# A change to a kernel

A Trainium2 kernel in raw Bass for eight cores. Each change is traced through the code before it is run; then its result is given, and at the end why.

## The inputs

From the reference program:

~~~python
kernel_name = 'mk_adaln_d1_jaxref_r8_b117b3'
~~~

The reference program's inputs, by name, type and shape, before any split over the cores:

~~~text
L0_attn_input_states: float32 [4, 512, 512]
L0_attn_in_proj_w: float32 [18560, 512]
L0_attn_conv_w: float32 [10240, 1, 4]
L0_attn_conv_b: float32 [10240]
L0_attn_dt_bias: float32 [128]
L0_attn_A_log: float32 [128]
L0_attn_D: float32 [128]
L0_attn_norm_w: float32 [8192]
L0_attn_out_w: float32 [512, 8192]
L0_ffn_W_base: float32 [512, 512]
L0_ffn_b_base: float32 [512]
L0_ffn_W_router: float32 [8, 512]
L0_ffn_lora_A: float32 [8, 16, 512]
L0_ffn_lora_B: float32 [8, 512, 16]
L0_c: float32 [4, 512]
L0_wmod: float32 [512, 3072]
~~~

## The kernel

This version passes the check below. Parts that the changes do not touch are left out, as marked.

~~~python
from contextlib import ExitStack
import concourse.bass as bass
from concourse import mybir
F32 = mybir.dt.float32
F16 = mybir.dt.float16
BF16 = mybir.dt.bfloat16
U32 = mybir.dt.uint32
ALU = mybir.AluOpType
ACT = mybir.ActivationFunctionType
AX = mybir.AxisListType
P = 128
NCORES = 8
# ... lines 13 to 16 left out
PRE = PT * P
KT = D // P
H, HP, NS, NG = 128, 64, 128, 8
HG = H // NG
HH = HG // 2
CH = HH * HP
GC = 2 * CH
XB = GC // P
NA = XB + 2
# ... lines 26 to 33 left out
NT = NG * MT
# ... lines 35 to 50 left out
NPB = 3
# ... lines 52 to 79 left out
LAST_O = step_pieces(NT - 1)
# ... lines 81 to 84 left out
def build(nc, x_in, w_in, wdt_in, conv_in, small_in, d_in, nw_in,
          wb_in, bb_in, wlr_in, lb_in, c_in, cr_in, wmod_in, out):
    with ExitStack() as ctx:
        def sb(name, shape, dt=F32):
            return ctx.enter_context(nc.sbuf_tensor(name, shape, dt))
        def sem(name):
            return ctx.enter_context(nc.semaphore(name))
# ... lines 92 to 118 left out
        yin = sb("yin", [P, 2, CH])
# ... lines 120 to 128 left out
        cdec = sb("cdec", [P, H])
        dcol = sb("dcol", [P, H])
        conv_c = sb("conv_c", [P, NG * NA * 5])
        nw64 = sb("nw64", [P, NG * XB])
        sumsq = sb("sumsq", [P, 2, 2])
        rs_tmp = sb("rs_tmp", [P, 2])
        rstd = sb("rstd", [P, 2])
        neghalf = sb("neghalf", [P, PT + MT])
        small = sb("small", [P, 4])
        mod_sb = sb("mod_sb", [P, 6 * KT])
        mod_pre = sb("mod_pre", [P, 2 * KT])
        silu_c = sb("silu_c", [P, KT])
        c_sb = sb("c_sb", [P, KT])
        one = sb("one", [1, 1])
        bn = sb("bn", [P, 6])
        mv = sb("mv", [P, PT + MT, 2])
        ve = sb("ve", [P, PT + MT])
        lnr = sb("lnr", [P, PT + MT])
        iota8 = sb("iota8", [P, NE])
        rt = sb("rt", [P, 12, NE])
        rt_i = sb("rt_i", [P, NE], U32)
        xs = xall[:, 0:2, :].rearrange("p a n -> p (a n)").rearrange("p (t n) -> p t n", t=PT + MT)
        hm_space = xall[:, 4:6, :].rearrange("p a n -> p (a n)")
        hm = [hm_space[:, i * L:(i + 1) * L] for i in range(4)]
        ones = dec[:, 0, 0:PRE]
        wdt_raw = sg[:, 0, :]
# ... lines 155 to 160 stand in the diff
        wmod_sb = [w[:].rearrange("p a n -> p (a n)").bitcast(F32).rearrange("p (k n) -> p k n", k=KT) for w in (wo_hi, wo_lo)]
        f_big = wg_hi[:, 0, :, :, :].rearrange("p h k n -> p (h k n)").bitcast(F32)
        f_big2 = wg_lo[:, 0, :, :, :].rearrange("p h k n -> p (h k n)").bitcast(F32)
        f_wb = f_big[:, 0:KT * D].rearrange("p (k n) -> p k n", k=KT)
        f_wlr = f_big2[:, 0:KT * LR].rearrange("p (k n) -> p k n", k=KT)
        f_lb = f_big2[:, KT * LR:KT * LR + D]
        f_bb = f_big2[:, KT * LR + D:KT * LR + 2 * D]
        f_ga, f_gb = z[:, 0, :], z[:, 1, :]
        f_x = [z[:, 2 + i, :] for i in range(MT)]
        f_x1 = [xall[:, i, 0:D] for i in range(MT)]
        f_xn = [xall[:, i, D:2 * D] for i in range(MT)]
        f_hT = [xall[:, 2 + i, 0:D].rearrange("p (k n) -> p k n", k=KT) for i in range(MT)]
        f_o = [xall[:, 2 + i, D:2 * D] for i in range(MT)]
        f_hw = [BT[:, i, 0:P] for i in range(MT)]
        f_hwT = [BT[:, i, P:2 * P] for i in range(MT)]
        banks = [ctx.enter_context(nc.psum_tensor(f"bank{i}", [P, 512], F32)) for i in range(8)]
        proj = banks[0:NPB]
        xbank, gbank, sbank, ybank, obank = banks[NPB:8]
        ln_bank = (proj[0], proj[1], xbank, gbank)
        c_ld, cr_ld, wdt_ld, small_ld, conv_ld, nw_ld, d_ld = (sem(n) for n in ("c_ld", "cr_ld", "wdt_ld", "small_ld", "conv_ld", "nw_ld", "d_ld"))
        x_ld = [sem(f"x_ld{t}") for t in range(PT + MT)]
        wmod_ld = [[sem(f"wmod_ld{i}{h}") for h in "ab"] for i in range(2)]
        raw_ld = [sem(f"raw_ld{i}") for i in range(NR)]
        lo_done = [sem(f"lo_done{i}") for i in range(NR)]
        dec_ld = [sem(f"dec_ld{i}") for i in range(ND)]
        const_ready, silu_step, modps_done, modc_done, pre_ready, rows_done = (
            sem(n) for n in ("const_ready", "silu_step", "modps_done", "modc_done", "pre_ready", "rows_done"))
# ... lines 188 to 195 stand in the diff
            sem(n) for n in ("hi_done", "blk_done", "blk_free", "tap0_done", "tap_done", "xc_done"))
        tx_done, tx_free, tg_done, tg_free = (sem(n) for n in ("tx_done", "tx_free", "tg_done", "tg_free"))
        is_done, is_free, state_scaled, px_done = (sem(n) for n in ("is_done", "is_free", "state_scaled", "px_done"))
        arg_done, exp_done, s_done, shi_done, slo_done = (sem(n) for n in ("arg_done", "exp_done", "s_done", "shi_done", "slo_done"))
        xdt_done, xw_done, xhi_done, xlo_done, xd_done = (sem(n) for n in ("xdt_done", "xw_done", "xhi_done", "xlo_done", "xd_done"))
        intra_done, ysum_done, yall_done, sg_done, gm_done, sq_done = (
            sem(n) for n in ("intra_done", "ysum_done", "yall_done", "sg_done", "gm_done", "sq_done"))
        rs_step, rstd_done, gn_done, ghi_done, out_done, acc_done = (
            sem(n) for n in ("rs_step", "rstd_done", "gn_done", "ghi_done", "out_done", "acc_done"))
        fw_ld, fx_ld, fg_ld, out_st = (sem(n) for n in ("fw_ld", "fx_ld", "fg_ld", "out_st"))
        fxm_done, fx1_done, fbn_done, fmv_done, fve_done, flnr_done, fxn_done, fT_done, fh_done, fbb_done = (
            sem(n) for n in ("fxm_done", "fx1_done", "fbn_done", "fmv_done", "fve_done", "flnr_done", "fxn_done", "fT_done", "fh_done", "fbb_done"))
        flr_done, frt_step, fexp_done, fhw_done, fhwT_ps, fhwT_done, fo_ps, fom_done, fo_done = (
            sem(n) for n in ("flr_done", "frt_step", "fexp_done", "fhw_done", "fhwT_ps", "fhwT_done", "fo_ps", "fom_done", "fo_done"))
        blk = ctx.enter_context(nc.Block())
        def heads(ap, n):
            return ap.unsqueeze(2).to_broadcast([P, HH, n])
        def hview(ap, n):
            return ap.rearrange("p (h n) -> p h n", n=n)
        def half(ap, h):
            return hview(ap[:, h * CH:(h + 1) * CH], HP)
        def col(T, arr, h):
            return cols[:, T % MT, T // MT, arr, h * HH:(h + 1) * HH]
        def head_cols(v, g, h):
            return v[:, g * HG + h * HH:g * HG + (h + 1) * HH]
        def conv_w(g, j, k):
            o = (g * NA + j) * 5 + k
            return conv_c[:, o:o + 1]
# ... lines 224 to 255 left out
        def piece_parts(p):
# ... lines 257 to 265 left out
            for i in range(2):
                k = 2 * p[2] + i
                res.append((wo_hi[:, k, :], wo_lo[:, k, :], r[:, i * D:(i + 1) * D], nw64[:, p[1] * XB + k:p[1] * XB + k + 1]))
            return res
        def split_lo(dve, V, p):
            i = PIDX[p]
            dve.wait_ge(hi_done, i + 1)
            parts = piece_parts(p)
            for q, (hi, lo, r, scale) in enumerate(parts):
                ins = V.scalar_tensor_tensor(lo, r, scale, hi, op0=ALU.mult, op1=ALU.subtract)
                if q == len(parts) - 1:
                    ins.then_inc(lo_done[i % NR], 1)
        def scores_rest(eng, e, T, h):
            eng.wait_ge(shi_done, 2 * T + h + 1)
            e.tensor_tensor(s_lo[:, h, :], dec_buf(T, h), s_hi[:, h, :], ALU.subtract).then_inc(slo_done, 1)
# ... lines 281 to 286 left out
        def _(sp):
            def load_piece(p):
                i = PIDX[p]
                wait_pos(sp, lo_done[i % NR], i // NR)
                sp.dma_start(raw[:, i % NR, :], w_in[i]).then_inc(raw_ld[i % NR], 16)
            def load_dec(T, h):
                if T >= NT:
                    return
                if T == 0:
                    sp.wait_ge(cum_st, 16)
                u = 2 * T + h
                wait_pos(sp, slo_done, u - ND + 1)
                src = cum_dram.rearrange("m (g f h) i -> m g f (h i)", g=NG, f=2)[T % MT, T // MT, h, :]
                sp.dma_start(dec_buf(T, h), src.partition_broadcast(P)).then_inc(dec_ld[u % ND], 16)
            def load_wmod(n):
                if n in (2, 3):
                    sp.wait_ge(modc_done, n - 1)
                if n in (4, 5):
                    sp.wait_ge(modps_done, n - 3)
                src = wmod_in[n].rearrange("p (k n) -> p k n", k=KT)
                for k in range(0, KT, KT // 2):
                    sp.dma_start(wmod_sb[n % 2][:, k:k + KT // 2, :], src[:, k:k + KT // 2, :]).then_inc(wmod_ld[n % 2][2 * k // KT], 16)
            xv = x_in.rearrange("(t p) d -> p t d", p=P)
            for t in range(PT + MT):
                sp.dma_start(xs[:, t, :], xv[:, t, :]).then_inc(x_ld[t], 16)
            def decay_consts():
                sp.wait_ge(cols_done, 3)
                sp.dma_start(cdec_dram.rearrange("(o g h) -> o g h", o=1, g=NG), cols[P - 1:P, 0, :, 2, :]).then_inc(cdec_st, 16)
                sp.wait_ge(cdec_st, 16)
                sp.dma_start(cdec[:], cdec_dram.partition_broadcast(P)).then_inc(cdec_ld, 16)
            def gate_rows(T):
                if T != 1:
                    return
                sp.wait_ge(gate_step, 8)
                sp.dma_start(gate_dram.rearrange("(o i) d -> o i d", o=1), acc[0:1, :, :]).then_inc(gate_st, 16)
            def piece(T, i):
                q = step_pieces(T)
                if T < NT - 2 and (2 if T == 0 else 0) <= i < len(q):
                    load_piece(q[i])
            def last_pieces(T):
                if T != NT - 2:
                    return
                for p in step_pieces(NT - 1):
                    load_piece(p)
            def end_loads(T):
                if T != NT - 2:
                    return
                sp.wait_ge(blk_done, gate_pos(NT - 3, 1) + 1)
                for dst, src in ((f_wb, wb_in), (f_wlr, wlr_in), (f_lb, lb_in), (f_bb, bb_in.partition_broadcast(P))):
                    sp.dma_start(dst, src).then_inc(fw_ld, 16)
                sp.wait_ge(xc_done, NBLK)
                sp.wait_ge(tx_done, x_block(NBLK - 1) + 1)
                sp.wait_ge(gate_st, 16)
                for i, dst in enumerate((f_ga, f_gb)):
                    sp.dma_start(dst, gate_dram[i].partition_broadcast(P)).then_inc(fg_ld, 16)
                for i in range(MT):
                    sp.dma_start(f_x[i], x_in[PRE + i * P:PRE + (i + 1) * P, :]).then_inc(fx_ld, 16)
# ... lines 344 to 354 stand in the diff
                load_piece(PRO_PIECES[4])
                load_wmod(5)
                load_piece(PRO_PIECES[5])
                sp.dma_start(dcol[:], d_in.partition_broadcast(P)).then_inc(d_ld, 16)
                load_piece(PRO_PIECES[6])
                load_piece(PRO_PIECES[7])
                load_piece(PRO_PIECES[8])
                load_piece(PRO_PIECES[9])
                load_piece(PRO_PIECES[10])
                load_piece(PRO_PIECES[11])
                load_dec(0, 0)
                load_piece(step_pieces(0)[0])
                load_dec(0, 1)
                load_piece(step_pieces(0)[1])
                decay_consts()
            def step(T):
                gate_rows(T)
                load_dec(T + 1, 0)
                piece(T, 0)
                piece(T, 1)
                piece(T, 2)
                load_dec(T + 1, 1)
                piece(T, 3)
                piece(T, 4)
                piece(T, 5)
                piece(T, 6)
# ... lines 381 to 389 left out
            for i in range(MT):
                sp.wait_ge(fo_done, i + 1)
                sp.dma_start(out[i * P:(i + 1) * P, :], f_o[i]).then_inc(out_st, 16)
            sp.wait_ge(out_st, 16 * MT)
        @blk.tensor
        def _(pe):
            mm, tr = nc.tensor.matmul, nc.tensor.transpose
            def three(out_ap, pairs, n_k, parts=None):
                for k in range(n_k):
# ... lines 399 to 401 left out
                    mm(out_ap, ah, bh, start=(k == 0), stop=False)
                    mm(out_ap, ah, bl, start=False, stop=False)
                    last = mm(out_ap, al, bh, start=False, stop=(k == n_k - 1))
# ... lines 405 to 426 left out
            def scores(T):
# ... lines 428 to 432 left out
                mm(xbank[:, 0:P], BT[:, g % 2, PRE + m * P:PRE + (m + 1) * P], CT[:, g % 2, m * P:(m + 1) * P], start=True, stop=True).then_inc(tx_done, 1)
# ... lines 434 to 442 left out
            def out_half(T, h):
                if T < 0:
                    return
                pe.wait_ge(tg_free, 2 * T + h + 1)
                if h == 0:
                    wait_pos(pe, acc_done, T)
                    if T == 0:
                        pe.wait_ge(rows_done, 2)
                hb = XB // 2
                for k in range(h * hb, h * hb + hb):
                    if T % MT == 0 and k % 2 == 0:
                        wait_split(pe, ("o", T // MT, k // 2))
                    mm(obank[:, :], gT_hi[:, k, :], wo_hi[:, k, :], start=(k == 0), stop=False)
                    mm(obank[:, :], gT_hi[:, k, :], wo_lo[:, k, :], start=False, stop=False)
                    r = mm(obank[:, :], gT_lo[:, k, :], wo_hi[:, k, :], start=False, stop=(k == XB - 1))
                if h == 1:
                    r.then_inc(out_done, 1)
            def out_product(T):
                out_half(T, 0)
                out_half(T, 1)
            def is_bank(key):
                wait_pos(pe, is_free, ISPOS[key])
            def inter(T, h):
# ... lines 466 to 468 left out
                mm(sbank[:, :], CT[:, g % 2, m * P:(m + 1) * P], state[:, g % 2, h * CH:(h + 1) * CH], start=True, stop=True).then_inc(is_done, 1)
            def prefix_state(g, h):
# ... lines 471 to 478 left out
                for t in range(PT):
                    r = mm(sbank[:, :], Btok[:, g % 2, t, :], pre_x(t)[:, h * CH:(h + 1) * CH], start=(t == 0), stop=(t == PT - 1))
                r.then_inc(is_done, 1)
            def tile_state(g, h):
                is_bank(("st", g, h))
                pe.wait_ge(xw_done, 2 * g + h + 1)
                mm(sbank[:, :], Btok[:, g % 2, PT, :], xw[:, h, :], start=True, stop=True).then_inc(is_done, 1)
# ... lines 486 to 520 left out
                    g_transposes(T - 1, 0)
                if m == 1:
                    g_transposes(T - 1, 0)
                gate(T, 1)
                x_transposes(s + 2 - LAG)
                if m == 0:
                    tile_state(g, 0)
                if m == 0:
                    g_transposes(T - 1, 1)
                if m == 1:
                    g_transposes(T - 1, 1)
                project(s + 3)
                intra(T, 1)
                if m == 0:
                    tile_state(g, 1)
                else:
                    prefix_state(g + 1, 0)
                project(s + 4)
                x_transposes(s + 3 - LAG)
                out_product(T - 1)
                x_transposes(s + 4 - LAG)
            def modulation(n):
                if n == 2:
                    pe.wait_ge(silu_step, 2)
                wait_pos(pe, rows_done, n - 2)
                for i in range(2):
                    pe.wait_ge(wmod_ld[n % 2][i], 16 * (n // 2 + 1))
# ... lines 548 to 553 stand in the diff
                    pe.wait_ge(xn_done, PT + MT)
                for t in range(PT + MT):
                    r = tr(ln_bank[k][:, t * P:(t + 1) * P], xs[:, t, k * P:(k + 1) * P], ident[:])
# ... lines 557 to 562 stand in the diff
                pe.wait_ge(rows_done, 2)
                for m in range(MT):
                    for a, arr in enumerate((2, 0, 3, 1)):
                        r = tr((gbank, sbank)[m][:, a * P:(a + 1) * P], hm[arr][:, PRE + m * P:PRE + (m + 1) * P], ident[:])
                    r.then_inc(dtT_done, 1)
                for t in range(PT):
# ... lines 569 to 574 stand in the diff
                modulation(2)
                project(0)
                project(1)
                modulation(3)
                project(2)
                project(3)
                project(4)
                x_transposes(0)
                x_transposes(1)
                project(5)
                x_transposes(2)
                project(6)
                x_transposes(3)
                project(7)
                x_transposes(4)
                project(8)
                dt_transposes()
                x_transposes(5)
                project(9)
                x_transposes(6)
                project(10)
                x_transposes(7)
                project(11)
                x_transposes(8)
                x_transposes(9)
                scores(0)
            lead()
            pe.wait_ge(cols_done, 3)
# ... lines 603 to 610 left out
            def ffn_router(i):
# ... lines 612 to 616 left out
                for k in range(KT):
                    pe.wait_ge(fh_done, KT * i + k + 1)
                    r = mm((sbank, ybank)[i][:, 0:LR], f_hT[i][:, k, :], f_wlr[:, k, :], start=(k == 0), stop=(k == KT - 1))
                r.then_inc(flr_done, 1)
            def ffn_base(i):
                pe.wait_ge(sg_done, 2 * NT)
                pe.wait_ge(fh_done, KT * (i + 1))
                for k in range(KT):
                    mm(proj[i][:, :], f_hT[i][:, k, :], f_wb[:, k, :], start=(k == 0), stop=False)
# ... lines 626 to 630 left out
            def ffn_lora(i):
                pe.wait_ge(fhwT_done, i + 1)
                mm(proj[i][:, :], f_hwT[i], f_lb, start=False, stop=True).then_inc(fo_ps, 1)
            def tail():
                gate(NT - 2, 0)
                inter(NT - 2, 0)
                intra(NT - 2, 0)
                prefix_state(NG - 1, 1)
                scores(NT - 1)
                inter(NT - 2, 1)
                g_transposes(NT - 3, 0)
                gate(NT - 2, 1)
                tile_state(NG - 1, 0)
                g_transposes(NT - 3, 1)
                intra(NT - 2, 1)
                tile_state(NG - 1, 1)
                out_half(NT - 3, 0)
                out_half(NT - 3, 1)
                inter(NT - 1, 0)
                gate(NT - 1, 0)
                intra(NT - 1, 0)
                inter(NT - 1, 1)
                g_transposes(NT - 2, 0)
                gate(NT - 1, 1)
                g_transposes(NT - 2, 1)
                intra(NT - 1, 1)
                out_half(NT - 2, 0)
                out_half(NT - 2, 1)
                g_transposes(NT - 1, 0)
# ... lines 660 to 667 stand in the diff
                ffn_router(1)
                ffn_base(1)
                ffn_lora(0)
                ffn_turn(1)
                ffn_lora(1)
            for T in range(NT - MT):
                step(T)
            tail()
        @blk.scalar
        def _(act):
            A = nc.scalar.activation
            def split_hi(p):
                i = PIDX[p]
                act.wait_ge(raw_ld[i % NR], 16 * (i // NR + 1))
                if p[0] == "x":
                    q = p[1] * NPAIR + p[2]
                    if q >= NXP:
                        act.wait_ge(blk_done, PPOS[("A", 2 * (q - NXP) + 1)] + 1)
                elif p[0] == "g":
                    if p[1] >= 2:
                        act.wait_ge(blk_done, gate_pos(MT * (p[1] - 2) + MT - 1, p[2]) + 1)
                else:
                    if p[1] == 0:
                        act.wait_ge(modc_done, 4)
                    wait_pos(act, out_done, MT * p[1])
                    act.wait_ge(nw_ready, 1)
# ... lines 694 to 712 left out
            def silu(n):
# ... lines 714 to 723 left out
                A(dst, z[:, n % NZ, lo:w], ACT.Silu).then_inc(xc_done, 1)
# ... lines 725 to 746 left out
            def gate_silu(T, h):
# ... lines 748 to 750 left out
                A(sg[:, h, :], proj[pos % NPB][:, :], ACT.Silu, scale=1.0 / WS).then_inc(sg_done, 1)
# ... lines 752 to 763 left out
            def decay_arg(T, h):
                if T >= NT:
                    return
                if T == 0:
                    act.wait_ge(cols_done, 3)
# ... lines 769 to 775 left out
            def decay(T, h):
                if T >= NT:
                    return
                act.wait_ge(arg_done, 2 * T + h + 1)
                A(dec_buf(T, h), dec_buf(T, h), ACT.Exp, scale=-1.0).then_inc(exp_done, 1)
            def s_head(T, h):
                if T >= NT:
                    return
                u = 2 * T + h
                act.wait_ge(s_done, u + 1)
                wait_pos(act, intra_done, u - 1)
                A(s_hi[:, h, :], dec_buf(T, h), ACT.Copy).then_inc(shi_done, 1)
# ... lines 788 to 797 left out
            def step(T):
# ... lines 799 to 811 left out
                s_head(T, 1)
                tap0(s + 1)
                silu(s)
                norm(T - 1)
                x_evac(s + 1 - LAG)
                heads_of(1)
                gate_silu(T, 0)
                tap0(s + 2)
                gT_head(T - 1, 0)
                heads_of(2)
                heads_of(3)
                x_head(T + 1, 0)
                gT_head(T - 1, 1)
                x_evac(s + 2 - LAG)
                x_evac(s + 3 - LAG)
                tap0(s + 3)
                silu(s + 1)
                gate_silu(T, 1)
                silu(s + 2)
                heads_of(4)
                heads_of(5)
                squares(T, 0)
                heads_of(6)
                tap0(s + 4)
                silu(s + 3)
                decay(T + 1, 0)
                x_evac(s + 4 - LAG)
                decay_arg(T + 1, 1)
# ... lines 840 to 847 stand in the diff
                act.wait_ge(wdt_ld, 16)
                A(dtw_hi.rearrange("p k n -> p (k n)"), wdt_raw, ACT.Copy, scale=WS).then_inc(dtw_step, 1)
            def dt_a():
                act.wait_ge(small_ld, 16)
                A(small[:, 3:4], small[:, 1:2], ACT.Exp).then_inc(dtp, 1)
            def h_full(k):
                if k == 0:
                    act.wait_ge(pre_ready, 2)
                act.wait_ge(lnT_done, k + 1)
                A(z[:, k, 0:PRE], ln_bank[k][:, 0:PRE], ACT.Identity, bias=mod_pre[:, k:k + 1], scale=mod_pre[:, KT + k:KT + k + 1]).then_inc(hf_done[k], 1)
                A(z[:, k, PRE:L], ln_bank[k][:, PRE:L], ACT.Identity, bias=mod_sb[:, k:k + 1], scale=mod_sb[:, KT + k:KT + k + 1]).then_inc(hf_done[k], 1)
            def h_high(k):
                act.wait_ge(hf_done[k], 2)
                A(hT_hi[:, k, :], z[:, k, :], ACT.Copy).then_inc(hhi_done, 1)
            def dt_bias():
                act.wait_ge(dtps_done, 1)
                A(hm[0], sbank[:, :], ACT.Identity, bias=small[:, 0:1], scale=1.0 / WS).then_inc(dtp, 1)
            def dt_exp():
                act.wait_ge(dtp, 2)
                A(hm[1], hm[0], ACT.Abs).then_inc(dtp, 1)
                act.wait_ge(dtp, 3)
                A(hm[1], hm[1], ACT.Exp, scale=-1.0).then_inc(dtp, 1)
            def dt_ln():
                act.wait_ge(dtc_done, 1)
                A(hm[2], hm[2], ACT.Ln).then_inc(dtp, 1)
                act.wait_ge(dtp, 6)
                A(hm[3], hm[2], ACT.Exp, scale=-1.0).then_inc(dtp, 1)
            def dt_decays():
                act.wait_ge(scan_done, 3)
                A(hm[3][:, PRE:L], hm[2][:, PRE:L], ACT.Exp, scale=-1.0).then_inc(dlast_done, 1)
                act.dma_start(cum_dram.rearrange("m h i -> h m i"), hm[2][:, PRE:L].rearrange("p (m i) -> p m i", m=MT)).then_inc(cum_st, 16)
                act.wait_ge(scan_done, 5)
                A(hm[1], hm[1], ACT.Exp).then_inc(dtp, 1)
                A(hm[0][:, PRE:L], hm[0][:, PRE:L], ACT.Copy, scale=XS).then_inc(dlast_done, 1)
# ... lines 882 to 890 stand in the diff
                h_full(2)
                h_high(2)
                h_high(3)
                split_hi(PRO_PIECES[0])
                split_hi(PRO_PIECES[1])
                split_hi(PRO_PIECES[2])
                dt_bias()
                dt_exp()
                tap0(0)
                copy_row(2)
                dt_ln()
                copy_row(5)
                tap0(1)
                silu(0)
                split_hi(PRO_PIECES[3])
                tap0(2)
                tap0(3)
                x_evac(0)
                silu(1)
                tap0(4)
                x_evac(1)
                split_hi(PRO_PIECES[4])
                silu(2)
                dt_decays()
                tap0(5)
                x_evac(2)
# ... lines 917 to 921 left out
                x_evac(4)
                split_hi(PRO_PIECES[5])
                tap0(7)
                silu(6)
                split_hi(PRO_PIECES[6])
                x_evac(5)
                split_hi(PRO_PIECES[7])
                tap0(8)
                tap0(9)
                split_hi(PRO_PIECES[8])
                x_evac(6)
                split_hi(PRO_PIECES[9])
                silu(7)
                silu(8)
                tap0(10)
                x_evac(7)
                x_head(0, 0)
                split_hi(PRO_PIECES[10])
                split_hi(PRO_PIECES[11])
                tap0(11)
                x_evac(8)
                silu(9)
                decay_arg(0, 0)
                x_evac(9)
                silu(10)
                decay(0, 0)
# ... lines 948 to 958 stand in the diff
            def ffn_columns(i):
                act.wait_ge(fT_done, i + 1)
                for k in range(KT):
                    A(f_hT[i][:, k, :], (xbank, gbank)[i][:, k * P:(k + 1) * P], ACT.Identity,
                      bias=mod_sb[:, 3 * KT + k:3 * KT + k + 1], scale=mod_sb[:, 4 * KT + k:4 * KT + k + 1]).then_inc(fh_done, 1)
            def ffn_exp(i):
                act.wait_ge(frt_step, 12 * i + 2)
                A(rt[:, 2, :], rt[:, 1, :], ACT.Exp, accum_out=rt[:, 3, 3:4]).then_inc(fexp_done, 1)
            def ffn_turned(i):
                act.wait_ge(fhwT_ps, i + 1)
                A(f_hwT[i], obank[:, i * P:(i + 1) * P], ACT.Copy).then_inc(fhwT_done, 1)
            def tail():
                decay_arg(NT - 1, 0)
                squares(NT - 3, 1)
                s_head(NT - 2, 1)
                norm(NT - 3)
                gate_silu(NT - 2, 0)
                x_head(NT - 2, 1)
                gT_head(NT - 3, 0)
                x_head(NT - 1, 0)
                decay_arg(NT - 1, 1)
                gate_silu(NT - 2, 1)
# ... lines 981 to 993 stand in the diff
                split_hi(LAST_O[2])
                split_hi(LAST_O[3])
                gT_head(NT - 2, 1)
                squares(NT - 1, 0)
                gate_silu(NT - 1, 1)
                squares(NT - 1, 1)
                exp_table()
                norm(NT - 1)
                gT_head(NT - 1, 0)
                gT_head(NT - 1, 1)
                ffn_columns(0)
                ffn_exp(0)
                ffn_columns(1)
                ffn_exp(1)
                ffn_turned(0)
                ffn_turned(1)
            for T in range(NT - MT):
                step(T)
            tail()
        @blk.vector
        def _(dve):
            V = nc.vector
            def tap(n, s):
                if block(n) is None:
                    return
                g, j = BLOCKS[n]
# ... lines 1020 to 1052 left out
            def y_inter(T, h):
# ... lines 1054 to 1057 left out
                V.tensor_tensor(hview(yin[:, h, :], HP), hview(sbank[:, :], HP), heads(col(T, 2, h), HP), ALU.mult).then_inc(is_free, 1)
            def prefix_state(g, h):
# ... lines 1060 to 1062 left out
                V.tensor_copy(state[:, g % 2, h * CH:(h + 1) * CH], sbank[:, :]).then_inc(is_free, 1)
            def tile_state(g, h):
# ... lines 1065 to 1067 left out
                V.tensor_tensor(st, st, sbank[:, :], ALU.add).then_inc(is_free, 1)
# ... lines 1069 to 1073 left out
            def mask_scores(T):
                if T >= NT:
                    return
                if T == 0:
                    dve.wait_ge(const_ready, 7)
# ... lines 1079 to 1099 left out
            def mod_columns(n):
                if n == 0:
                    dve.wait_ge(silu_step, 1)
                w = wmod_sb[n % 2]
                for c in range(KT):
# ... lines 1105 to 1107 left out
                    r = V.scalar_tensor_tensor(w[:, c, :], w[:, c, :], 1.0, silu_row, op0=ALU.mult, op1=ALU.mult, accum_out=mod_sb[:, k:k + 1])
# ... lines 1109 to 1150 left out
            def step(T):
# ... lines 1152 to 1154 left out
                def rest_of(i):
                    if q[i] is not None:
                        split_lo(dve, V, q[i])
# ... lines 1158 to 1202 left out
                if DVE_LAST <= T + 1 < NT:
                    scores_rest(dve, V, T + 1, 0)
# ... lines 1205 to 1208 left out
            V.memset(ones, 1.0).then_inc(const_ready, 1)
            V.memset(neghalf[:], -0.5).then_inc(const_ready, 1)
            V.memset(one[:], 1.0).then_inc(const_ready, 1)
# ... lines 1212 to 1224 left out
            def dtw_low():
                dve.wait_ge(wdt_ld, 16)
                dve.wait_ge(dtw_step, 1)
                V.scalar_tensor_tensor(dtw_lo.rearrange("p k n -> p (k n)"), wdt_raw, WS, dtw_hi.rearrange("p k n -> p (k n)"),
                                       op0=ALU.mult, op1=ALU.subtract).then_inc(dtw_step, 1)
# ... lines 1230 to 1244 left out
            def conv_scale():
                dve.wait_ge(conv_ld, 16)
                cc = conv_c[:].rearrange("p (n f) -> p n f", f=5)
                V.tensor_scalar(cc[:, :, 0:4], cc[:, :, 0:4], 1.0 / WS, None, ALU.mult).then_inc(conv_ready, 1)
            def norm_scale():
                dve.wait_ge(nw_ld, 16)
                V.tensor_scalar(nw64[:], nw64[:], WS, None, ALU.mult).then_inc(nw_ready, 1)
            def dt_log1p(i):
                if i == 0:
                    dve.wait_ge(dtp, 4)
                    V.tensor_scalar(hm[2], hm[1], 1.0, None, ALU.add).then_inc(dtp, 1)
                elif i == 1:
                    dve.wait_ge(dtp, 5)
                    V.scalar_tensor_tensor(hm[1], hm[2], -1.0, hm[1], op0=ALU.add, op1=ALU.subtract).then_inc(dtc_done, 1)
                elif i == 2:
                    dve.wait_ge(dtc_done, 1)
                    dve.wait_ge(dtp, 7)
                    V.tensor_tensor(hm[1], hm[1], hm[3], ALU.mult).then_inc(dtp, 1)
                elif i == 3:
                    dve.wait_ge(dtp, 8)
                    V.tensor_tensor(hm[1], hm[2], hm[1], ALU.subtract).then_inc(dtp, 1)
                elif i == 4:
                    dve.wait_ge(dtp, 9)
                    V.scalar_tensor_tensor(hm[0], hm[0], 0.0, hm[1], op0=ALU.max, op1=ALU.add).then_inc(dtp, 1)
                elif i == 5:
                    dve.wait_ge(dtp, 10)
                    V.tensor_scalar(hm[1], hm[0], small[:, 3:4], None, ALU.mult).then_inc(dtp, 1)
            def dt_scan():
                dve.wait_ge(dtp, 11)
                dve.wait_ge(const_ready, 3)
                for a, b in [(0, PRE)] + [(PRE + m * P, PRE + (m + 1) * P) for m in range(MT)]:
                    V.tensor_tensor_scan(hm[2][:, a:b], ones[:, 0:b - a], hm[1][:, a:b], 0.0, ALU.mult, ALU.add).then_inc(scan_done, 1)
            def dt_last():
                dve.wait_ge(scan_done, 3)
                pre_v, main_v = hm[2][:, 0:PRE], hm[2][:, PRE:L].rearrange("p (m i) -> p m i", m=MT)
                V.tensor_scalar(hm[1][:, 0:PRE], pre_v, pre_v[:, PRE - 1:PRE], None, ALU.subtract).then_inc(scan_done, 1)
                V.tensor_tensor(hm[1][:, PRE:L].rearrange("p (m i) -> p m i", m=MT), main_v, main_v[:, :, P - 1:P].to_broadcast([P, MT, P]), ALU.subtract).then_inc(scan_done, 1)
            def dt_weights():
                dve.wait_ge(dtp, 12)
                V.scalar_tensor_tensor(hm[1][:, 0:PRE], hm[1][:, 0:PRE], small[:, 2:3], hm[0][:, 0:PRE], op0=ALU.mult, op1=ALU.mult).then_inc(dlast_done, 1)
            def lay_columns():
                for m in range(MT):
                    dve.wait_ge(dtT_done, m + 1)
                    dst = cols[:, m].rearrange("p g a h -> p a g h")
                    src = (gbank, sbank)[m][:, :].rearrange("p (a g h) -> p a g h", a=4, g=NG)
                    V.tensor_scalar(dst[:, 0:1], src[:, 0:1], -1.0, None, ALU.mult)
                    V.tensor_copy(dst[:, 1:4], src[:, 1:4]).then_inc(cols_done, 1)
                dve.wait_ge(dtT_done, 3)
                V.tensor_copy(pw[:].rearrange("p t n -> p (t n)"), ybank[:, 0:PT * P]).then_inc(cols_done, 1)
            def lead():
# ... lines 1295 to 1311 left out
                split_lo(dve, V, PRO_PIECES[0])
                split_lo(dve, V, PRO_PIECES[1])
                dt_log1p(0)
                split_lo(dve, V, PRO_PIECES[2])
# ... lines 1316 to 1333 left out
                split_lo(dve, V, PRO_PIECES[3])
# ... lines 1335 to 1344 left out
                split_lo(dve, V, PRO_PIECES[4])
# ... lines 1346 to 1349 left out
                split_lo(dve, V, PRO_PIECES[5])
                lay_columns()
                split_lo(dve, V, PRO_PIECES[6])
# ... lines 1353 to 1358 left out
                split_lo(dve, V, PRO_PIECES[7])
# ... lines 1360 to 1363 left out
                split_lo(dve, V, PRO_PIECES[8])
                tap(10, 2)
                split_lo(dve, V, PRO_PIECES[9])
                tap(10, 3)
                split_lo(dve, V, PRO_PIECES[10])
                tap(11, 1)
                tap(11, 2)
                split_lo(dve, V, PRO_PIECES[11])
# ... lines 1372 to 1376 left out
            def route(i):
                lr = (sbank, ybank)[i]
                def router(n_, ins):
                    ins.then_inc(frt_step, 1)
                    dve.wait_ge(frt_step, 12 * i + n_)
                dve.wait_ge(flr_done, i + 1)
                router(1, V.max(rt[:, 0, :], lr[:, H:LR]))
                router(2, V.tensor_scalar(rt[:, 1, :], rt[:, 0, :], rt[:, 0, 0:1], None, ALU.subtract))
                router(3, V.max_index(rt_i[:], rt[:, 0, :], lr[:, H:LR]))
                router(4, V.tensor_copy(rt[:, 6, :], rt_i[:]))
                dve.wait_ge(fexp_done, i + 1)
                router(5, V.reciprocal(rt[:, 3, 0:1], rt[:, 3, 3:4]))
                router(6, V.tensor_scalar(rt[:, 5, 0:2], rt[:, 2, 0:2], rt[:, 3, 0:1], None, ALU.mult))
                router(7, V.tensor_tensor(rt[:, 3, 1:2], rt[:, 5, 0:1], rt[:, 5, 1:2], ALU.add))
                router(8, V.reciprocal(rt[:, 3, 2:3], rt[:, 3, 1:2]))
                router(9, V.tensor_scalar(rt[:, 7, 0:2], rt[:, 5, 0:2], rt[:, 3, 2:3], 2.0, ALU.mult, ALU.mult))
                router(10, V.tensor_scalar(rt[:, 8, :], iota8[:], rt[:, 6, 0:1], rt[:, 7, 0:1], ALU.is_equal, ALU.mult))
                router(11, V.tensor_scalar(rt[:, 9, :], iota8[:], rt[:, 6, 1:2], rt[:, 7, 1:2], ALU.is_equal, ALU.mult))
                router(12, V.tensor_tensor(rt[:, 10, :], rt[:, 8, :], rt[:, 9, :], ALU.add))
                V.tensor_tensor(f_hw[i].rearrange("p (e r) -> p e r", e=NE), lr[:, 0:H].rearrange("p (e r) -> p e r", e=NE),
                                rt[:, 10, :].unsqueeze(2).to_broadcast([P, NE, R]), ALU.mult).then_inc(fhw_done, 1)
            def ffn_out(i):
                dve.wait_ge(fo_ps, i + 1)
                dve.wait_ge(fbb_done, 1 + MT)
                V.tensor_tensor(f_o[i], proj[i][:, :], f_gb, ALU.mult).then_inc(fom_done, 1)
                dve.wait_ge(fom_done, i + 1)
                V.tensor_tensor(f_o[i], f_o[i], f_x1[i], ALU.add).then_inc(fo_done, 1)
            def tail():
                weigh(NT - 2, 1)
                y_inter(NT - 2, 0)
                prefix_state(NG - 1, 1)
                mask_scores(NT - 1)
                scores_rest(dve, V, NT - 2, 1)
                y_all(NT - 2, 0)
                gate_product(dve, V, NT - 2, 0)
                y_inter(NT - 2, 1)
                gT_rest(NT - 3, 0)
                tile_state(NG - 1, 0)
                gT_rest(NT - 3, 1)
                y_all(NT - 2, 1)
                tile_state(NG - 1, 1)
                gate_product(dve, V, NT - 2, 1)
                weigh(NT - 1, 0)
                scores_rest(dve, V, NT - 1, 0)
# ... lines 1421 to 1430 stand in the diff
                split_lo(dve, V, LAST_O[2])
                y_all(NT - 1, 1)
                split_lo(dve, V, LAST_O[3])
                gate_product(dve, V, NT - 1, 1)
                gT_rest(NT - 2, 1)
                mixed_so_far(0)
                mixed_so_far(1)
                mixed(0)
                gT_rest(NT - 1, 0)
# ... lines 1440 to 1449 stand in the diff
            for T in range(NT - MT):
                step(T)
            tail()
        @blk.gpsimd
        def _(pool):
            G = nc.gpsimd
            def x_dt(T, h):
                if T >= NT:
                    return
                g, m = divmod(T, MT)
                u = 2 * T + h
                if m == 0:
                    pool.wait_ge(tx_free, last_x(g, h) + 1)
                wait_pos(pool, xlo_done, u - 1)
                G.tensor_tensor(hview(xdt[:, h, :], HP), half(main_x(g, m), h), heads(col(T, 1, h), HP), ALU.mult).then_inc(xdt_done, 1)
                if m == 0:
                    if g >= 1:
                        pool.wait_ge(is_done, ISPOS[("st", g - 1, h)] + 1)
                    pool.wait_ge(xdt_done, u + 1)
                    G.tensor_tensor(hview(xw[:, h, :], HP), hview(xdt[:, h, :], HP), heads(col(T, 3, h), HP), ALU.mult).then_inc(xw_done, 1)
            def x_rest(T, h):
                if T >= NT:
                    return
                pool.wait_ge(xhi_done, 2 * T + h + 1)
                G.tensor_tensor(xdt_lo[:, h, :], xdt[:, h, :], xdt_hi[:, h, :], ALU.subtract).then_inc(xlo_done, 1)
            def prefix_x(h):
# ... lines 1476 to 1485 left out
            def y_sum(T, h):
# ... lines 1487 to 1489 left out
                G.tensor_tensor(gh, gh, yin[:, h, :], ALU.add).then_inc(ysum_done, 1)
# ... lines 1491 to 1498 left out
            def s_rest(T, h):
                if T < DVE_LAST:
                    scores_rest(pool, G, T, h)
# ... lines 1502 to 1532 left out
            G.memset(ident[:], 0.0).then_inc(const_ready, 1)
            pool.wait_ge(const_ready, 4)
            G.affine_select(out=ident[:], in_=ident[:], compare_op=ALU.not_equal, fill=1.0, base=0, pattern=[[-1, P]], channel_multiplier=1).then_inc(const_ready, 1)
            G.memset(tri[:], SS).then_inc(const_ready, 1)
            pool.wait_ge(const_ready, 6)
            G.affine_select(out=tri[:], in_=tri[:], compare_op=ALU.is_ge, fill=0.0, base=0, pattern=[[1, P]], channel_multiplier=-1).then_inc(const_ready, 1)
# ... lines 1539 to 1547 left out
            pool.wait_ge(cols_done, 3)
# ... lines 1549 to 1662 left out
~~~

## The check

Each version is built for the chip and then run in the instruction-level simulator with its race detector on. The run must end, and the outputs must be finite and agree with the reference within bounds. A version can fail by a data race, a semaphore race, a deadlock, NaN or inf, wrong values, a read of memory that it has not written, or a refusal by the build. The simulator fills memory that was never written with NaN and refuses most reads of bytes that still belong to an earlier tile.

## Change 1, to the kernel above

~~~diff
--- before.py
+++ after.py
@@ -155,6 +155,7 @@
         def mod_row(m):
             return acc[0:1, (m == 5) * 1, :]
         silu_row = yin[:, 0, :]
+        c_row = yin[0:1, 1, :]
         gate_tmp = [state[0:1, 1, i * CH:(i + 1) * CH] for i in range(2)]
         dtw_hi = s_hi[:, 0, 0:KT * H].rearrange("p (k n) -> p k n", k=KT)
         dtw_lo = s_lo[:, 0, 0:KT * H].rearrange("p (k n) -> p k n", k=KT)
@@ -188,8 +189,8 @@
         bn_done, mv_done, ve_done, lnr_done, xn_done, lnT_done, hhi_done, hlo_done = (
             sem(n) for n in ("bn_done", "mv_done", "ve_done", "lnr_done", "xn_done", "lnT_done", "hhi_done", "hlo_done"))
         hf_done = [sem(f"hf_done{k}") for k in range(KT)]
-        dtw_step, dtps_done, dtp, scan_done, dlast_done, dtT_done, cols_done, dtc_done = (
-            sem(n) for n in ("dtw_step", "dtps_done", "dtp", "scan_done", "dlast_done", "dtT_done", "cols_done", "dtc_done"))
+        crow_done, dtw_step, dtps_done, dtp, scan_done, dlast_done, dtT_done, cols_done, dtc_done = (
+            sem(n) for n in ("crow_done", "dtw_step", "dtps_done", "dtp", "scan_done", "dlast_done", "dtT_done", "cols_done", "dtc_done"))
         cum_st, cdec_st, cdec_ld, gate_st, gate_step = (sem(n) for n in ("cum_st", "cdec_st", "cdec_ld", "gate_st", "gate_step"))
         conv_ready, nw_ready = sem("conv_ready"), sem("nw_ready")
         hi_done, blk_done, blk_free, tap0_done, tap_done, xc_done = (
@@ -344,11 +345,13 @@
             def lead():
                 load_wmod(0)
                 load_wmod(1)
-                sp.dma_start(nw64[:], nw_in).then_inc(nw_ld, 16)
+                sp.dma_start(wdt_raw, wdt_in).then_inc(wdt_ld, 16)
                 load_piece(PRO_PIECES[0])
+                sp.dma_start(conv_c[:], conv_in).then_inc(conv_ld, 16)
                 load_piece(PRO_PIECES[1])
                 load_wmod(2)
                 load_piece(PRO_PIECES[2])
+                sp.dma_start(nw64[:], nw_in).then_inc(nw_ld, 16)
                 load_piece(PRO_PIECES[3])
                 load_wmod(3)
                 load_wmod(4)
@@ -548,6 +551,10 @@
                 for k in range(KT):
                     r = mm(obank[0:1, :], silu_c[:, k:k + 1], wmod_sb[n % 2][:, k, :], start=(k == 0), stop=(k == KT - 1))
                 r.then_inc(modps_done, 1)
+            def spread_c():
+                pe.wait_ge(const_ready, 1)
+                pe.wait_ge(cr_ld, 16)
+                mm(sbank[:, :], ones[0:1, 0:P], c_row, start=True, stop=True).then_inc(crow_done, 1)
             def ln_transposes(k):
                 if k == 0:
                     pe.wait_ge(const_ready, 5)
@@ -557,6 +564,7 @@
                 r.then_inc(lnT_done, 1)
             def dt_product():
                 pe.wait_ge(dtw_step, 2)
+                pe.wait_ge(silu_step, 1)
                 three(sbank[:, :], lambda k: (dtw_hi[:, k, :], dtw_lo[:, k, :], hT_hi[:, k, :], hT_lo[:, k, :]), KT, hlo_done).then_inc(dtps_done, 1)
             def dt_transposes():
                 pe.wait_ge(dlast_done, 4)
@@ -569,6 +577,7 @@
                     r = tr(ybank[:, t * P:(t + 1) * P], hm[1][:, t * P:(t + 1) * P], ident[:])
                 r.then_inc(dtT_done, 1)
             def lead():
+                spread_c()
                 for k in range(KT):
                     ln_transposes(k)
                 dt_product()
@@ -660,8 +669,8 @@
                 g_transposes(NT - 1, 1)
                 out_half(NT - 1, 0)
                 ffn_transposes(0)
+                out_half(NT - 1, 1)
                 ffn_router(0)
-                out_half(NT - 1, 1)
                 ffn_base(0)
                 ffn_transposes(1)
                 ffn_turn(0)
@@ -840,8 +849,8 @@
                 s_head(T + 1, 0)
                 decay(T + 1, 1)
             def silu_both():
-                act.wait_ge(cr_ld, 16)
-                A(silu_row, silu_row, ACT.Silu).then_inc(silu_step, 1)
+                act.wait_ge(crow_done, 1)
+                A(silu_row, sbank[:, :], ACT.Silu).then_inc(silu_step, 1)
                 act.wait_ge(c_ld, 16)
                 A(silu_c[:], c_sb[:], ACT.Silu).then_inc(silu_step, 1)
             def dtw_high():
@@ -882,9 +891,9 @@
                 act.wait_ge(dtp, 12)
                 A(hm[1][:, PRE:L], hm[1][:, PRE:L], ACT.Copy, scale=1.0 / XS).then_inc(dlast_done, 1)
             def lead():
+                silu_both()
                 dtw_high()
                 dt_a()
-                silu_both()
                 h_full(0)
                 h_high(0)
                 h_high(1)
@@ -948,11 +957,9 @@
                 decay_arg(0, 1)
                 decay(0, 1)
                 s_head(0, 0)
-            act.dma_start(silu_row, cr_in.partition_broadcast(P)).then_inc(cr_ld, 16)
+            act.dma_start(c_row, cr_in.rearrange("(o d) -> o d", o=1)).then_inc(cr_ld, 16)
             act.dma_start(c_sb[:], c_in).then_inc(c_ld, 16)
             act.dma_start(small[:, 0:3], small_in).then_inc(small_ld, 16)
-            act.dma_start(wdt_raw, wdt_in).then_inc(wdt_ld, 16)
-            act.dma_start(conv_c[:], conv_in).then_inc(conv_ld, 16)
             lead()
             def exp_table():
                 A(mod_pre[:, 0:1], neghalf[:, 0:1], ACT.Exp)
@@ -981,13 +988,13 @@
                 gT_head(NT - 3, 1)
                 squares(NT - 2, 0)
                 decay(NT - 1, 0)
+                decay(NT - 1, 1)
                 s_head(NT - 1, 0)
                 squares(NT - 2, 1)
-                decay(NT - 1, 1)
                 split_hi(LAST_O[0])
                 x_head(NT - 1, 1)
+                s_head(NT - 1, 1)
                 norm(NT - 2)
-                s_head(NT - 1, 1)
                 gate_silu(NT - 1, 0)
                 gT_head(NT - 2, 0)
                 split_hi(LAST_O[1])
@@ -1421,10 +1428,10 @@
                 accumulate(NT - 3)
                 weigh(NT - 1, 1)
                 y_inter(NT - 1, 0)
-                split_lo(dve, V, LAST_O[0])
+                scores_rest(dve, V, NT - 1, 1)
                 y_inter(NT - 1, 1)
                 y_all(NT - 1, 0)
-                scores_rest(dve, V, NT - 1, 1)
+                split_lo(dve, V, LAST_O[0])
                 gate_product(dve, V, NT - 1, 0)
                 gT_rest(NT - 2, 0)
                 split_lo(dve, V, LAST_O[1])
@@ -1440,10 +1447,10 @@
                 gT_rest(NT - 1, 1)
                 ffn_stats(0)
                 ffn_norm(0)
-                route(0)
                 mixed(1)
                 ffn_stats(1)
                 ffn_norm(1)
+                route(0)
                 route(1)
                 ffn_out(0)
                 ffn_out(1)
~~~

### Trace

1. The hunks in diff order.
 - New view `c_row = yin[0:1, 1, :]`, beside `silu_row = yin[:, 0, :]`.
 - New semaphore `crow_done`.
 - SP `lead`: `wdt_raw` and `conv_c` loads join the SP queue; the `nw64` load moves behind piece 2.
 - PE: new `spread_c` (reads `ones`, `c_row`; writes `sbank`; waits `const_ready`, `cr_ld`; increments `crow_done`).
 - PE `dt_product` gains a wait on `silu_step`.
 - PE `lead` opens with `spread_c()`.
 - PE tail: `out_half(NT - 1, 1)` goes ahead of `ffn_router(0)`.
 - ACT: `silu_both` reads `sbank` and waits `crow_done`; it moves to the head of `lead`. Two ACT DMAs go and `cr_in` becomes a one-row load.
 - ACT tail: `decay(NT - 1, 1)` and `s_head(NT - 1, 1)` move earlier.
 - DVE tail: `scores_rest(NT - 1, 1)` and `split_lo(LAST_O[0])` trade places; `route(0)` moves behind `ffn_norm(1)`.

2. `c_row` shape. HG = 16, HH = 8, CH = 8*64 = 512, so `yin[0:1, 1, :]` is [1, 512] fp32. `silu_row` fills half 0 on all partitions, so `c_row` in half 1 does not overlap it. The writer is `act.dma_start(c_row, ...)`, which counts 16 into `cr_ld`, and the reader waits `pe.wait_ge(cr_ld, 16)`. That is the full increment, so the row has landed. The next writer of half 1 is `y_inter(T, 1)`, far behind `dt_product`; PE completes matmuls in order and its waits follow `spread_c`. Closed.

3. Is the product legal? The stationary operand is `ones[0:1, 0:P]`, [1, 128]; the moving one is [1, 512]; the output is [128, 512] fp32, one bank of 2 KiB. Both inputs start at partition 0. `start=True` overwrites. Each output row is 1.0 * c, which is the broadcast the DMA used to make.

4. Who orders the write of `ones` before this read? `ones = dec[:, 0, 0:PRE]` is written by DVE: `V.memset(ones, 1.0).then_inc(const_ready, 1)`. PE waits `pe.wait_ge(const_ready, 1)`. The other increments of `const_ready` are:
 - DVE: `V.memset(neghalf[:], -0.5)` and `V.memset(one[:], 1.0)`, one each;
 - Pool: `G.memset(ident[:], 0.0).then_inc(const_ready, 1)`, with no printed wait in front of it in the Pool body.
 Pool's memset and DVE's first memset are on different engines, and no printed line orders them. Schedule one: DVE finishes `ones`, the count is 1, PE passes rightly. Schedule two: Pool finishes `ident`, the count is 1, PE passes with `ones` not written. The value 1 therefore can be met by two different increments, and only one of them stands for the bytes read.

5. Do the older waits share the ambiguity? Pool's `wait_ge(const_ready, 4)` needs all three of DVE's and its own, in any order: unique. PE's 5 needs the first `affine_select`, which itself stands behind 4: unique. DVE's `wait_ge(const_ready, 3)` in `dt_scan` stands behind `dtp >= 11`, and `dtp` is fed through `dt_product`, behind `ln_transposes` and its wait for 5: all four have happened. Only the new wait for 1 is open.

6. Does `cr_ld` close it by another route? That DMA is issued by ACT at its start with no printed wait on DVE, and the skill page on DMA gives about 2 µs of fixed cost. This makes the memset very likely finished in time, but it is time and not an order. The wait stays ambiguous. The value read in a simulated run would probably be 1.0.

7. `sbank` hand-over. PE writes it and increments `crow_done`; ACT waits 1 and reads it; `silu_step` becomes 1; `dt_product` waits `silu_step >= 1` before rewriting `sbank`. `ln_transposes` in between uses proj 0, proj 1, `xbank` and `gbank`. `silu_step` is incremented only by ACT, a strict FIFO, so 1 means the `silu_row` activation. No PSUM conflict.

8. Could the new head of the lead lock up? PE needs `const_ready` and `cr_ld`, and both come without PE or an ACT compute instruction. ACT then waits `crow_done`. `dtw_high` waits `wdt_ld`, loaded by SP after `load_wmod(0)` and `load_wmod(1)`, which have no waits for n = 0, 1. `conv_ld` follows piece 0. These run through.

9. `nw64` now sits behind `load_wmod(2)`, which waits `modc_done >= 1`. Should DVE call `norm_scale` ahead of `mod_columns(0)`, DVE and SP would wait on each other. The order of DVE's `lead` there is left out (lines 1295 to 1311), so nothing is concluded.

10. `ones` is overwritten later by `load_dec(0, 0)`, which waits `cum_st >= 16`. That DMA follows `scan_done`, itself behind `dt_product` and so behind `spread_c`. This write-after-read is ordered.

11. ACT and DVE tails. `s_head(NT-1, 1)` waits for the second score half and for `intra_done` 2NT-2, that is `intra(NT-2, 1)`. PE issues it before `inter(NT-1, 0)`, and DVE's `weigh(NT-1, 1)` precedes the moved `scores_rest`. ACT work ahead of the `s_head` is `split_hi(LAST_O[0])` and `x_head(NT-1, 1)`; neither printed call needs DVE's later `split_lo(LAST_O[0])`. No cycle is visible.

12. FFN tail. `route(0)` still runs before `route(1)`, so `frt_step` goes 1 to 12, then 13 to 24. PE issues `out_half(NT-1, 1)` before the router, and its `tg_free` comes from `gT_rest(NT-1, 1)`, ahead of `ffn_stats(0)` on DVE. `mixed(1)` and `ffn_norm(1)` no longer stand behind `route(0)`. ACT's `ffn_exp(0)` waits for `frt_step` 2, and the printed tail holds nothing behind that call that `ffn_norm(1)` would need. `ffn_turn(0)` follows `ffn_transposes(1)`, whose inputs now come earlier. It runs through.

13. Weighing. The finding is the `const_ready >= 1` wait: Pool's `ident` memset or DVE's `ones` memset can satisfy it, and this holds whatever the timing. A detector may name it by the semaphore or by the unordered access to `ones`; the cause is a count that different increments can meet, so the semaphore class ranks first and the data race second. The unseen `norm_scale` place is a lesser risk. The forecast is a semaphore race at PE's first wait.

Verdict before the run: it fails with a semaphore race (chance of passing: 10 in 100).

### Result

The version failed with a semaphore race.

~~~text
SemaphoreRace: PE (I-368) waits for semaphore $128 const_ready >= 1, which can be met by Pool (I-7771) (incremented it to 1) and also by DVE (I-6024) (incremented it to 2), DVE (I-6025) (incremented it to 3), DVE (I-6026) (incremented it to 4): on hardware the wait may pass after either.
~~~

## Trying a fix

Step 4 found this fault: PE's `const_ready >= 1` in `spread_c` can be met by Pool's `ident` memset (I-7771, the count of 1) before the three DVE memsets (I-6024 to I-6026, the counts of 2 to 4). The repair must wait for all four, which step 5 shows a count of 4 does.

~~~diff
--- before.py
+++ after.py
@@ -553,5 +553,5 @@
                 r.then_inc(modps_done, 1)
             def spread_c():
-                pe.wait_ge(const_ready, 1)
+                pe.wait_ge(const_ready, 4)
                 pe.wait_ge(cr_ld, 16)
                 mm(sbank[:, :], ones[0:1, 0:P], c_row, start=True, stop=True).then_inc(crow_done, 1)
~~~

A count of 4 needs Pool's first memset and all three of DVE's, so `ones` is written. Pool's later increments stand behind its own wait for 4 and cannot replace a counted one. The four memsets have no printed wait before them, so no cycle is visible. The remaining risk is a fault hidden by the early stop: the place of `norm_scale` against the later `nw64` load, or the reordered tails, where left-out lines matter. Chance of passing: 85 in 100.

The patched version passed the check.

The pass agrees with the printed code, in which 4 counts all three DVE memsets and Pool's `ident`, and it shows that no fault hid behind the first in the simulator; the patched version was not run on a chip. It cures the fault and keeps the whole change. PE now also waits for three tiles that the product does not read. "must wait for all four" is too strong: a semaphore of its own on the `ones` memset would also supply the order. No other printed wait needs mending.

## Why change 1 failed

The deciding rule is in the message: a count must not be one that different, mutually unordered increments can meet, unless the waiting engine already knows that they have happened, as DVE does from its earlier waits for its 3 in step 5. An increment outside the count is safe when it is ordered after the wait, or after the counted ones, as Pool's `affine_select` is behind its wait for 4. Before the change PE's first printed wait on this semaphore was the 5 in `ln_transposes`, and no PE read of `ones` is printed there.

On a chip no semaphore would order the read of `ones` behind its write; stale values would spoil `silu_row`. The `cr_ld` wait probably hides this, since a DMA has about 2 µs of fixed cost by the Trainium skill's page "DMA: Bandwidth & Descriptors", but that is time and not an order. Harm was not run.

The trace in hindsight. The forecast of the trace was right. Steps 4 and 5 decided it: the first lists increments of both engines that can come first, the second shows which counts are unique. Step 6 rightly refused to take the `cr_ld` delay as an order. Recounted: HG 16, HH 8, CH 512; `intra_done` 2NT-2 matches `u - 1`. Step 4 is incomplete where it gives "The other increments": Pool's two `affine_select` instructions and its `tri` memset also increment `const_ready`, but they stand behind Pool's wait for 4 and cannot supply the first count. Steps 9, 11 and 12 touch left-out bodies (DVE's `lead`, `x_head`, `gT_rest`, `ffn_norm`); the patched version keeps those orders and passed, which settles their deadlock doubts for the simulator. The value that PE would have read from `ones` in the failing version was not shown by any run.

To carry over. When a change adds an early wait on a semaphore that several engines increment, list every increment that can arrive first, and check that the chosen count cannot be reached without the write of the bytes about to be read, nor by different sets of unordered increments.
